# A change to a kernel

A Trainium2 kernel in raw Bass for eight cores. Each change is traced through the code before it is run; then its result is given, and at the end why.

## The inputs

From the reference program:

~~~python
kernel_name = 'mk_seq_preln_d1_jaxref_2048_480d27'
~~~

The reference program's inputs, by name, type and shape, before any split over the cores:

~~~text
L0_attn_u: float32 [1, 8192, 2048]
L0_attn_A_factors: float32 [8, 2, 2]
L0_attn_W_b_rank: float32 [2048, 64]
L0_attn_W_b_state: float32 [64, 256]
L0_attn_W_c_rank: float32 [256, 64]
L0_attn_W_c_model: float32 [64, 2048]
L0_attn_D_vec: float32 [2048]
L0_ffn_gate_w: int32 [8192, 2048]
L0_ffn_gate_scale: float32 [8192]
L0_ffn_up_w: int32 [8192, 2048]
L0_ffn_up_scale: float32 [8192]
L0_ffn_down_w: int32 [2048, 8192]
L0_ffn_down_scale: float32 [2048]
~~~

## The kernel

This version passes the check below. Parts that the changes do not touch are left out, as marked.

~~~python
import numpy as np
import concourse.bass as bass
import concourse.mybir as mybir
from concourse.bass_utils import run_bass_kernel_spmd
from contextlib import ExitStack
F32 = mybir.dt.float32
BF16 = mybir.dt.bfloat16
F16 = mybir.dt.float16
U8 = mybir.dt.uint8
AF = mybir.ActivationFunctionType
ALU = mybir.AluOpType
NCORE = 8
T = 1024
H = 512
KC = 16
D = 2048
NG = 4
NP = 8
UG = 3 * NP
NU = NG * UG
WB = NP * 128
NX = 8
NR = 3
NW = 3
EPS = 1e-5
def build_nc():
    nc = bass.Bass("TRN2", target_bir_lowering=False)
    u_in = nc.dram_tensor("u_in", [D, T], F32, kind="ExternalInput")
    w_d = nc.dram_tensor("w_d", [NU, 128, 4 * WB], U8, kind="ExternalInput")
    wbr_d = nc.dram_tensor("wbr_d", [128, KC * 64], F32, kind="ExternalInput")
    wcmt_d = nc.dram_tensor("wcmt_d", [128, KC * 64], F32, kind="ExternalInput")
    wbs_d = nc.dram_tensor("wbs_d", [64, 256], F32, kind="ExternalInput")
    wcr_d = nc.dram_tensor("wcr_d", [128, 128], F32, kind="ExternalInput")
    wcm_d = nc.dram_tensor("wcm_d", [64, D], F32, kind="ExternalInput")
    dv_d = nc.dram_tensor("dv_d", [128, KC], F32, kind="ExternalInput")
    dvr_d = nc.dram_tensor("dvr_d", [1, D], F32, kind="ExternalInput")
    af_d = nc.dram_tensor("af_d", [1, 32], F32, kind="ExternalInput")
    gsc_d = nc.dram_tensor("gsc_d", [128, 64], F32, kind="ExternalInput")
    usc_d = nc.dram_tensor("usc_d", [128, 64], F32, kind="ExternalInput")
    dsc_d = nc.dram_tensor("dsc_d", [128, KC], F32, kind="ExternalInput")
    out_d = nc.dram_tensor("out_d", [D, T], F32, kind="ExternalOutput")
    ctx = ExitStack()
    sb = lambda name, shape, dt: ctx.enter_context(nc.sbuf_tensor(name, shape, dt))
    sem = lambda name: ctx.enter_context(nc.semaphore(name))
    with nc.sbuf_tensor("xln", [128, KC * T], BF16) as xln:
# ... lines 46 to 48 left out
    sbe = lambda name, shape, dt: early.enter_context(nc.sbuf_tensor(name, shape, dt))
    with nc.sbuf_tensor("xu", [128, 3 * T], F16) as xu:
        pass
    xsq = sbe("xsq", [128, 4 * T], BF16)
    t3c = sbe("t3c", [128, D], BF16)
    rowa = sbe("rowa", [3, T], F32)
    rowc = sbe("rowc", [3, T], F32)
    cf = sbe("cf", [128, 2 * T], F16)
    early.close()
    xt = sb("xt", [128, 3 * NP * H], F16)
# ... lines 59 to 69 left out
    with nc.sbuf_tensor("x_sb", [128, KC * T], F32) as x_sb:
        pass
    hb = sb("hb", [128, 7 * NP * H], BF16)
    sg_sb = sb("sg_sb", [128, 4 * H], F32)
    early = ExitStack()
    with nc.sbuf_tensor("wt_sb", [128, 8 * 128], BF16) as wt_sb:
        pass
    q0_sb = sbe("q0_sb", [64, 256], F32)
    q1_sb = sbe("q1_sb", [64, 256], F32)
    q2_sb = sbe("q2_sb", [64, 256], F32)
    qt_sb = sbe("qt_sb", [128, 128], F32)
    wcr_sb = sbe("wcr_sb", [128, 128], F32)
    onesf = sbe("onesf", [128, 128], F32)
    ident = sbe("ident", [128, 128], F32)
    identb = sbe("identb", [128, 128], BF16)
    identh = sbe("identh", [128, 128], F16)
    wbr_f = sbe("wbr_f", [128, KC * 64], F32)
    wcm_f = sbe("wcm_f", [128, KC * 64], F32)
    wsum = sbe("wsum", [128, 64], F32)
    r2b = sbe("r2b", [128, T], BF16)
    early.close()
    ts0 = sb("ts0", [128, 4 * H], F32)
    ts1 = sb("ts1", [128, 4 * H], F32)
    ts_sb = (ts0, ts1)
# ... lines 94 to 102 left out
    dv_sb = sb("dv_sb", [128, KC], F32)
    dvq = sb("dvq", [128, KC], F32)
    dsum = sb("dsum", [128, 2], F32)
    ndm = sb("ndm", [128, 2], F32)
    st6 = sb("st6", [128, 8 * 6], F32)
    sm = sb("sm", [128, 12 * 8], F32)
    rcol = sb("rcol", [128, 2 * 8], BF16)
    t3x = sb("t3x", [128, T], BF16)
    t3w = sb("t3w", [65, D], BF16)
    zx = sb("zx", [65, T], BF16)
# ... lines 113 to 116 left out
    bank = [ctx.enter_context(nc.psum_tensor(f"bank{i}", [128, T], F32)) for i in range(4)]
    PA, PQ, PX, PS = bank
    Y = (PX, PS)
    PB = ((bank[0][:, 0:H], bank[0][:, H:T], bank[1][:, 0:H], bank[1][:, H:T]),
# ... lines 121 to 123 left out
    wbr_in = sem("wbr_in")
    wcm_in = sem("wcm_in")
    att_in = sem("att_in")
    t3w_in = sem("t3w_in")
    t3c_in = sem("t3c_in")
    scl_in = sem("scl_in")
    raw_in = [sem(f"raw_in{i}") for i in range(NR)]
    ident_set = sem("ident_set")
    idents_cp = sem("idents_cp")
    ones_set = sem("ones_set")
    zero_set = sem("zero_set")
    bfly = sem("bfly")
    wbr_sum = sem("wbr_sum")
    wbr_mm = sem("wbr_mm")
    wbr_cent = sem("wbr_cent")
    wcm_sum = sem("wcm_sum")
    wcm_mm = sem("wcm_mm")
    wcm_cent = sem("wcm_cent")
    wq1_done = sem("wq1_done")
    wdv_done = sem("wdv_done")
    wdv_sum = sem("wdv_sum")
    wdv_mm = sem("wdv_mm")
    wdv_cent = sem("wdv_cent")
    dvc_done = sem("dvc_done")
    dsum_done = sem("dsum_done")
    dsum_mm = sem("dsum_mm")
# ... lines 150 to 154 left out
    qt_mm = sem("qt_mm")
# ... lines 156 to 164 left out
    rowa_cp = sem("rowa_cp")
    rowc_cp = sem("rowc_cp")
    g_mm = sem("g_mm")
    g2_cp = [sem("g2_cp0"), sem("g2_cp1")]
    zx_cp = sem("zx_cp")
# ... lines 170 to 173 left out
    stat = sem("stat")
# ... lines 175 to 179 left out
    wt_done = sem("wt_done")
    r1_mm = sem("r1_mm")
    r1_cp = sem("r1_cp")
    r2_mm = sem("r2_mm")
    r2_cp = sem("r2_cp")
    sx_mm = sem("sx_mm")
    t3x_done = sem("t3x_done")
    cf_done = sem("cf_done")
    xr_done = sem("xr_done")
# ... lines 189 to 230 left out
    def xk(k, lo=0, hi=T):
        return x_sb[:, k * T + lo:k * T + hi]
    def tile8(a):
        return a.rearrange("p (t c) -> p t c", t=8)
    def sm8(i):
        return sm[:, i * 8:(i + 1) * 8]
    def res_chunk(n):
        gr, what, j = unit(n)
        ci = NP * gr + j - 1
        return ci if what == 0 and 0 <= ci < KC else None
    def xlnk(k, lo=0, hi=T):
        return xln[:, k * T + lo:k * T + hi]
    def xhk(k):
        return xh[:, k * T:(k + 1) * T]
    def half(hh):
        return hh * H, (hh + 1) * H
    def unit(n):
        gr, i = divmod(n + 2, UG)
        if i < 2 * NP:
            return gr, i % 2, i // 2
        return gr, 2, i - 2 * NP
    def c11_count(n):
        gr, what, j = unit(n)
        return 2 * NP * gr + (NP if what == 2 else 0) + j
    def pair_tiles(gr, j):
        return 2 * NP * gr + j, 2 * NP * gr + NP + j
    A11, A12, A22, S3, S1, S2, S4 = range(7)
    def wblk(n, b):
        return w_sb[(n + 2) % NW][:, b * WB:(b + 1) * WB]
    def wk(n, b, k):
        return w_sb[(n + 2) % NW][:, b * WB + k * 128:b * WB + (k + 1) * 128]
    B11, T3, B21, B22, T1, T2, T4 = range(7)
    def hk(b, j):
        return hb[:, (b * NP + j) * H:(b * NP + j + 1) * H]
    def xk16(b, k):
        if b < T1:
            o = ((b // 2) * NP + k) * T + (b % 2) * H
            return xh[:, o:o + H]
        o = ((b - T1) * NP + k) * H
        return xt[:, o:o + H]
    def xall(b):
        if b < T1:
            v = xh[:, (b // 2) * NP * T:(b // 2 + 1) * NP * T]
            v = v.rearrange("p (k s) -> p k s", s=T)
            return v[:, :, (b % 2) * H:(b % 2 + 1) * H]
        v = xt[:, (b - T1) * NP * H:(b - T1 + 1) * NP * H]
        return v.rearrange("p (k s) -> p k s", s=H)
    C11, U2, P1, U3 = range(4)
    def ts(n, i):
        return ts_sb[n % 2][:, i * H:(i + 1) * H]
    def sg(i):
        return sg_sb[:, i * H:(i + 1) * H]
    with nc.Block() as blk:
        @blk.sync
        def _(y):
            y.dma_start(wbr_f[:, :], wbr_d[:, :]).then_inc(wbr_in, 16)
            y.dma_start(wcm_f[:, :], wcmt_d[:, :]).then_inc(wcm_in, 16)
            per = KC // NX
            for q in range(NX):
                y.dma_start(x_v[:, per * q:per * (q + 1), :],
                            u_v[:, per * q:per * (q + 1), :]).then_inc(x_in[q], 16)
            for u in range(NR):
                y.dma_start(raw_sb[u][:, :], w_d[u, :, :]).then_inc(raw_in[u], 16)
            for c in range(KC):
                y.wait_ge(x_in[c * NX // KC], 16)
                y.dma_start(out_v[:, c, :], xk(c)).then_inc(x1_st, 16)
            y.dma_start(xs[:, :], u_v[:, 0, :]).then_inc(xs_in, 16)
            for u in range(NR, NU):
                if u < NR + 2:
                    y.wait_ge(conv0, 4 * (u - NR + 1))
                else:
                    y.wait_ge(conv, 2 * (u - NR - 1))
                y.dma_start(raw_sb[u % NR][:, :], w_d[u, :, :]).then_inc(raw_in[u % NR], 16)
                ci = res_chunk(u - 6)
                if ci is not None and ci > 0:
                    y.wait_ge(res_st, 16 * ci)
                    y.dma_start(xs[:, :], u_v[:, ci, :]).then_inc(xs_in, 16)
            y.wait_ge(out_st[1], 32 * 4 * (NG - 1))
            y.wait_ge(h_done, 4 * NP * NG)
            for i in range(2):
                y.dma_start(sg_sb[:, 2 * i * H:2 * (i + 1) * H],
                            out_v[:, (i + 1) * NP - 1, :]).then_inc(last_in[i], 16)
            n = NU - 3
            y.wait_ge(c22_done, n + 1)
            y.dma_start(out_v[:, KC - 1, H:T], sg(3)).then_inc(last_st, 16)
            y.wait_ge(c11_rd, c11_count(n))
            y.dma_start(out_v[:, NP - 1, 0:H], sg(0)).then_inc(last_st, 16)
            y.wait_ge(c21_done, n + 1)
            y.dma_start(out_v[:, KC - 1, 0:H], sg(2)).then_inc(last_st, 16)
            y.wait_ge(c12_done, n + 1)
            y.dma_start(out_v[:, NP - 1, H:T], sg(1)).then_inc(last_st, 16)
            y.wait_ge(last_st, 64)
        @blk.gpsimd
        def _(g):
            g.dma_start(t3w[0:64, :], wcm_d[:, :]).then_inc(t3w_in, 16)
            g.dma_start(t3w[64:65, :], dvr_d[:, :]).then_inc(t3w_in, 16)
            g.dma_start(gs_sb[:, :], gsc_d[:, :]).then_inc(scl_in, 16)
            g.dma_start(us_sb[:, :], usc_d[:, :]).then_inc(scl_in, 16)
            g.dma_start(ds_sb[:, :], dsc_d[:, :]).then_inc(scl_in, 16)
            g.wait_ge(ones_set, 1)
            g.affine_select(ident[:, :], onesf[:, :], pattern=[[1, 128]], base=0,
                            channel_multiplier=-1, compare_op=ALU.is_equal,
                            fill=0.0).then_inc(ident_set, 1)
            g.wait_ge(zero_set, 1)
            g.dma_start(t3c[64:65, :], dvr_d[:, :]).then_inc(t3c_in, 16)
            qs = (q0_sb, q1_sb)
            def butterfly(lvl):
                a, b = 1 << lvl, 128 >> lvl
                def v4(q):
                    return q[:, :].rearrange("p (a i b) -> p a i b", a=a, i=2, b=b)
                def fac(i):
                    col = lvl * 4 + 2 * i
                    f = af_sb[:, col:col + 2].unsqueeze(1).unsqueeze(3)
                    return f.to_broadcast([64, a, 2, b])
                src, dst, tmp = v4(qs[lvl % 2]), v4(qs[(lvl + 1) % 2]), v4(q2_sb)
                if lvl > 0:
                    g.wait_ge(bfly, 3 * lvl)
                g.tensor_mul(dst, src[:, :, 0:1, :].to_broadcast([64, a, 2, b]), fac(0)).then_inc(bfly, 1)
                g.tensor_mul(tmp, src[:, :, 1:2, :].to_broadcast([64, a, 2, b]), fac(1)).then_inc(bfly, 1)
                g.wait_ge(bfly, 3 * lvl + 2)
                g.tensor_add(dst, dst, tmp).then_inc(bfly, 1)
            g.wait_ge(af_in, 32)
            for lvl in range(8):
                butterfly(lvl)
            g.wait_ge(x1_st, 16 * KC)
            for n in range(NU - 3):
                gr, what, c = unit(n)
                ci = res_chunk(n)
                if ci is not None:
                    if c == 0:
                        for i in range(2):
                            g.wait_ge(out_st[i], 32 * 4 * gr)
                    g.wait_ge(res_done, 2 * (ci + 1))
                    g.dma_start(out_v[:, ci, :], xs[:, :], accum_op=ALU.add).then_inc(res_st, 16)
                if what == 2:
                    if c == 0:
                        g.wait_ge(res_st, 16 * min(KC, NP * (gr + 1) - 1))
                    if gr > 0:
                        g.wait_ge(out_st[c % 2], 32 * ((gr - 1) * 4 + c // 2 + 1))
                    g.wait_ge(c11_rd, c11_count(n))
                    g.wait_ge(ds_done, 3 * (gr * NP + c + 1))
                    g.dma_start(out_v[:, c, :], ts_sb[n % 2][:, 0:2 * H],
                                accum_op=ALU.add).then_inc(out_st[c % 2], 16)
                    g.dma_start(out_v[:, NP + c, :], ts_sb[n % 2][:, 2 * H:4 * H],
                                accum_op=ALU.add).then_inc(out_st[c % 2], 16)
            for i in range(2):
                g.wait_ge(out_st[i], 32 * (NG * NP // 2 - i))
        @blk.tensor
        def _(t):
            t.wait_ge(ones_set, 1)
            t.wait_ge(wbr_sum, 1)
            t.matmul(PS[:, 0:64], onesf[:, :], wsum[:, :], start=True, stop=True).then_inc(wbr_mm, 1)
            t.wait_ge(wcm_sum, 1)
            t.matmul(PS[:, H:H + 64], onesf[:, :], wsum[:, :],
                     start=True, stop=True).then_inc(wcm_mm, 1)
            t.wait_ge(dsum_done, 2)
            t.matmul(PS[:, 64:66], onesf[:, :], dsum[:, :], start=True, stop=True).then_inc(dsum_mm, 1)
            t.wait_ge(wdv_sum, 1)
            t.matmul(PS[:, H + 64:H + 128], onesf[:, :], wsum[:, :],
                     start=True, stop=True).then_inc(wdv_mm, 1)
            def t3c_tiles(half_of):
                t.wait_ge(idents_cp, 2)
                t.wait_ge(wq1_done, 1)
                t.wait_ge(ndm_done, 1)
                t.wait_ge(wdv_cent, 1)
                if half_of > 0:
                    t.wait_ge(t3c_cp, half_of)
                for i in range(8):
                    k = 8 * half_of + i
                    mm = t.matmul(PS[0:64, i * 128:(i + 1) * 128], wb[:, k * 128 + 64:(k + 1) * 128],
                                  identb[:, :], start=True, stop=True)
                mm.then_inc(t3c_mm, 1)
            def gram():
                t.wait_ge(t3c_cp, 2)
                for k in range(KC):
                    w = wb[:, k * 128 + 64:(k + 1) * 128]
                    mm = t.matmul(PS[0:64, 0:64], w, w, start=(k == 0), stop=(k == KC - 1))
                mm.then_inc(m_mm, 1)
            def state_t():
                t.wait_ge(ident_set, 1)
                t.wait_ge(bfly, 24)
                t.matmul(PS[:, H:H + 64], q0_sb[:, 0:128], ident[0:64, 0:64],
                         start=True, stop=True)
                t.matmul(PS[:, H + 64:H + 128], q0_sb[:, 128:256], ident[0:64, 0:64],
                         start=True, stop=True).then_inc(qt_mm, 1)
            def state_g():
                t.wait_ge(att_in, 32)
                t.wait_ge(qt_cp, 1)
                t.matmul(PS[0:64, H:H + 64], qt_sb[:, 0:64], wcr_sb[:, 0:64],
                         start=True, stop=False)
                t.matmul(PS[0:64, H:H + 64], qt_sb[:, 64:128], wcr_sb[:, 64:128],
                         start=False, stop=True).then_inc(gw_mm, 1)
            def pass_b(k):
                for hh in range(2):
                    lo, hi = half(hh)
                    mm = t.matmul(PQ[:, lo:hi], wb[:, k * 128:(k + 1) * 128], xlnk(k, lo, hi),
                                  start=(k == 0), stop=(k == KC - 1))
                mm.then_inc(b_mm, 1)
            for k in range(KC):
# ... lines 430 to 432 left out
                if k == 0:
                    t.wait_ge(wbr_cent, 1)
                    t.wait_ge(dvc_done, 4)
                for hh in range(2):
                    lo, hi = half(hh)
                    mm = t.matmul(PA[:, lo:hi], wa[:, k * 128:(k + 1) * 128], xlnk(k, lo, hi),
                                  start=st, stop=sp)
# ... lines 440 to 443 left out
                    mm = t.matmul(PX[0:3, lo:hi], wc[:, k * 4:k * 4 + 3], xsq[:, sq + lo:sq + hi],
                                  start=st, stop=sp)
                mm.then_inc(c_mm, 1)
                if k == 4:
                    t3c_tiles(0)
                if k == 6:
                    t3c_tiles(1)
                if k == 8:
                    gram()
                if k == 10:
                    state_t()
                if k == 12:
                    state_g()
                if k >= 6:
                    pass_b(k - 6)
            for k in range(KC - 6, KC):
                pass_b(k)
            t.wait_ge(gw_cp, 2)
            t.wait_ge(m_cp, 1)
            for hh in range(2):
                lo, hi = half(hh)
                t.wait_ge(p1s_cp[hh], 1)
                t.matmul(PS[:, lo:hi], g_sb[:, :], p1_sb[:, lo:hi],
                         start=True, stop=True).then_inc(g_mm, 1)
            for hh in range(2):
                lo, hi = half(hh)
                t.wait_ge(g2_cp[hh], 1)
                t.matmul(PQ[0:64, lo:hi], m_sb[:, :], g2_sb[0:64, lo:hi], start=False, stop=True,
                         skip_group_check=True).then_inc(mg_mm, 1)
            t.wait_ge(rowa_cp, 1)
            t.wait_ge(rowc_cp, 1)
            for i in range(8):
                t.matmul(PA[:, i * 6:i * 6 + 3], rowa[:, i * 128:(i + 1) * 128],
                         ident[0:3, 0:3], start=True, stop=True)
                mm = t.matmul(PA[:, i * 6 + 3:i * 6 + 6], rowc[:, i * 128:(i + 1) * 128],
                              ident[0:3, 0:3], start=True, stop=True)
            mm.then_inc(st_mm, 1)
            t.wait_ge(e_done, 2)
            for i in range(8):
# ... lines 483 to 485 left out
            def spread(ps, of, mm_sem):
                for i in range(8):
                    mm = t.matmul(ps[:, i * 128:(i + 1) * 128], of(i), identb[:, :],
                                  start=True, stop=True)
                    if i == 3:
                        mm.then_inc(mm_sem, 1)
                mm.then_inc(mm_sem, 1)
            t.wait_ge(rc_done, 1)
            spread(PQ, lambda i: rcol[:, i:i + 1].to_broadcast([128, 128]), r1_mm)
            t.wait_ge(rc_done, 2)
            spread(PX, lambda i: rcol[:, 8 + i:9 + i].to_broadcast([128, 128]), r2_mm)
            t.wait_ge(wt_done, 3)
            spread(PS, lambda i: wt_sb[:, i * 128:(i + 1) * 128], sx_mm)
            t.wait_ge(t3c_in, 16)
            def ymm(k):
                t.wait_ge(xu_done, k + 1)
                if k == 0:
                    t.wait_ge(t3x_done, 3)
                    t.wait_ge(r2_cp, 2)
                if k >= 2:
                    t.wait_ge(xln_done, k - 1)
                for hh in range(2):
                    lo, hi = half(hh)
                    t.matmul(Y[k % 2][:, lo:hi], t3c[0:97, k * 128:(k + 1) * 128], t3x[0:97, lo:hi],
                             start=True, stop=False)
                    mm = t.matmul(Y[k % 2][:, lo:hi], identh[:, :],
                                  xu[:, (k % 3) * T + lo:(k % 3) * T + hi], start=False, stop=True)
                mm.then_inc(y_mm, 1)
            def std(k, u):
                for i in range(4):
                    lo, hi = half(i % 2)
                    b = (A11, A12, S3, A22)[2 * (i // 2) + k // NP]
                    mm = t.matmul(PB[u][i], wk(u - 2, b, k % NP), xh[:, k * T + lo:k * T + hi],
                                  start=(k == 0), stop=(k == KC - 1))
                    if k == KC - 1:
                        mm.then_inc((std_gate, std_up)[u], 1)
                return mm
# ... lines 523 to 536 left out
            for n in range(NU - 2):
                gr, what, j = unit(n)
                BA, BB, BC, BD = PB[n % 2]
# ... lines 540 to 616 left out
                mm.then_inc(p3_mm, 1)
        @blk.scalar
        def _(s):
            s.dma_start(af_sb[:, :], af_d[0:1, :].to_broadcast([64, 32])).then_inc(af_in, 16)
            s.dma_start(q0_sb[:, :], wbs_d[:, :]).then_inc(af_in, 16)
            s.dma_start(wcr_sb[:, :], wcr_d[:, :]).then_inc(att_in, 16)
            s.dma_start(dv_sb[:, :], dv_d[:, :]).then_inc(att_in, 16)
            s.wait_ge(ones_set, 3)
            for k in range(KC):
                s.wait_ge(x_in[k * NX // KC], 16)
                if k >= 4:
                    s.wait_ge(c_mm, k - 3)
                s.activation(xsq[:, (k % 4) * T:(k % 4 + 1) * T], xk(k),
                             AF.Square).then_inc(x_sq, 1)
                if k in (6, 8):
                    i = (k - 6) // 2
                    s.wait_ge(t3c_mm, i + 1)
                    s.copy(t3c[0:64, i * T:(i + 1) * T], PS[0:64, :]).then_inc(t3c_cp, 1)
            def convert0(u, b):
                s.wait_ge(raw_in[u], 16)
                s.activation(wblk(u - 2, b), raw_sb[u][:, b * WB:(b + 1) * WB], AF.Identity,
                             bias=n128[:, :]).then_inc(conv0, 1)
            def rstd(i, var_sem):
                s.wait_ge(var_sem, 1)
                s.activation(sm8(8 + i), sm8(3 if i == 0 else 7), AF.Ln,
                             bias=eps_sb[:, :]).then_inc(ln_done, 1)
                s.wait_ge(ln_done, i + 1)
                s.activation(sm8(10 + i), sm8(8 + i), AF.Exp, scale=-0.5).then_inc(r_done, 1)
            s.wait_ge(a_mm, KC)
            s.copy(p1_sb[:, 0:H], PA[0:64, 0:H]).then_inc(p1s_cp[0], 1)
            s.wait_ge(p1s_cp[1], 1)
            s.copy(rowa[:, :], PA[64:67, :]).then_inc(rowa_cp, 1)
            s.wait_ge(g_mm, 1)
            s.copy(g2_sb[:, 0:H], PS[:, 0:H]).then_inc(g2_cp[0], 1)
            convert0(0, 0)
            rstd(0, var1)
# ... lines 653 to 661 left out
            s.wait_ge(sx_mm, 2)
            s.copy(t3x[64:128, :], PS[64:128, :]).then_inc(t3x_done, 1)
            convert0(0, 3)
            s.copy(zx[0:64, :], g2_sb[0:64, :]).then_inc(zx_cp, 1)
            s.activation(zx[64:65, :], rowa[0:1, :], AF.Identity, scale=-1.0).then_inc(zx_cp, 1)
            for k in range(KC):
                s.wait_ge(y_mm, k + 1)
                s.copy(xhk(k), Y[k % 2][:, :]).then_inc(xln_done, 1)
                if k % 4 == 3:
                    convert0(1, k // 4)
            s.wait_ge(scl_in, 48)
            s.wait_ge(x1_st, 16 * KC)
            def convert(n, b):
                if b == 0:
                    s.wait_ge(raw_in[(n + 2) % NR], 16 * ((n + 2) // NR + 1))
                    if n >= NW:
                        s.wait_ge(p3_mm, n - NW + 1)
                    elif n == 1:
                        s.wait_ge(std_gate, 4)
                    elif n == 2:
                        s.wait_ge(std_up, 4)
                s.activation(w_sb[(n + 2) % NW][:, b * WB:(b + 2) * WB],
                             raw_sb[(n + 2) % NR][:, b * WB:(b + 2) * WB], AF.Identity,
                             bias=n128[:, :]).then_inc(conv, 1)
# ... lines 686 to 694 left out
            for n in range(NU - 2):
                gr, what, j = unit(n)
                BA = PB[n % 2][0]
# ... lines 698 to 730 left out
        def _(v):
# ... lines 732 to 738 left out
            wbr_v = wbr_f[:, :].rearrange("p (k r) -> p k r", r=64)
            wcm_v = wcm_f[:, :].rearrange("p (k r) -> p k r", r=64)
            v.memset(wa_v[:, :, 64:128], 0.0)
            v.memset(t3c[64:128, :], 0.0)
            v.drain()
            v.memset(sel[0:64, 0:1], 2.0 / D)
            v.memset(sel[64:128, 1:2], 1.0 / D)
            v.memset(wa_v[:, :, 64:65], 1.0 / D)
            v.memset(wc_v[:, :, 0:1], 1.0 / D)
            v.memset(t3c[96:97, :], 1.0)
            v.drain().then_inc(zero_set, 1)
            v.wait_ge(zero_set, 1)
            v.memset(sm8(0), 0.0).then_inc(ones_set, 2)
            def stack_sum(src, sem_of):
                v.tensor_reduce(wsum[:, :], src[:, :].rearrange("p (k r) -> p r k", r=64),
                                axis=mybir.AxisListType.X, op=ALU.add).then_inc(sem_of, 1)
            def centre(dst, src, lo, sem_of):
                v.scalar_tensor_tensor(dst, PS[:, lo:lo + 64].unsqueeze(1).to_broadcast([128, KC, 64]),
                                       -1.0 / D, src, ALU.mult, ALU.add).then_inc(sem_of, 1)
            def cast(k):
                v.wait_ge(x_in[k * NX // KC], 16)
                v.tensor_copy(xlnk(k), xk(k)).then_inc(x_cast, 1)
            v.wait_ge(wbr_in, 16)
            stack_sum(wbr_f, wbr_sum)
            v.wait_ge(wbr_mm, 1)
            centre(wa_v[:, :, 0:64], wbr_v, 0, wbr_cent)
            v.wait_ge(wcm_in, 16)
            stack_sum(wcm_f, wcm_sum)
            v.wait_ge(att_in, 32)
            v.tensor_mul(dvq[:, :], dv_sb[:, :], dv_sb[:, :])
            v.tensor_scalar_mul(wa_v[:, :, 65:66], dv_sb[:, :].unsqueeze(2), 1.0 / D).then_inc(dvc_done, 1)
            v.drain()
            v.tensor_scalar_mul(wa_v[:, :, 66:67], dvq[:, :].unsqueeze(2), 1.0 / D).then_inc(dvc_done, 1)
            v.wait_ge(wcm_mm, 1)
            centre(wcm_v, wcm_v, H, wcm_cent)
            v.wait_ge(dvc_done, 2)
            for i in range(2):
                v.tensor_copy(wc_v[:, :, 1 + i:2 + i], wa_v[:, :, 65 + i:66 + i]).then_inc(dvc_done, 1)
                v.tensor_reduce(dsum[:, i:i + 1], wa_v[:, :, 65 + i], axis=mybir.AxisListType.X,
                                op=ALU.add).then_inc(dsum_done, 1)
            v.wait_ge(wcm_cent, 1)
            v.tensor_copy(wb_v[:, :, 64:128], wcm_v).then_inc(wq1_done, 1)
            v.wait_ge(ident_set, 1)
            v.tensor_copy(identb[:, :], ident[:, :]).then_inc(idents_cp, 1)
            v.tensor_copy(identh[:, :], ident[:, :]).then_inc(idents_cp, 1)
            cast(0)
            v.wait_ge(wq1_done, 1)
            v.tensor_mul(wcm_v, wcm_v,
                         dv_sb[:, :].unsqueeze(2).to_broadcast([128, KC, 64])).then_inc(wdv_done, 1)
            cast(1)
            v.wait_ge(wdv_done, 1)
            stack_sum(wcm_f, wdv_sum)
            cast(2)
            v.wait_ge(dsum_mm, 1)
            v.tensor_scalar_mul(ndm[:, :], PS[:, 64:66], -1.0).then_inc(ndm_done, 1)
            v.wait_ge(wdv_mm, 1)
            centre(wb_v[:, :, 0:64], wcm_v, H + 64, wdv_cent)
            for k in range(3, KC):
                cast(k)
                if k == 11:
                    v.wait_ge(m_mm, 1)
                    v.tensor_scalar_mul(m_sb[:, :], PS[0:64, 0:64], 0.5).then_inc(m_cp, 1)
                if k == 12:
                    v.wait_ge(qt_mm, 1)
                    v.tensor_copy(qt_sb[:, :], PS[:, H:H + 128]).then_inc(qt_cp, 1)
            v.memset(wt_sb[:, :], 0.0).then_inc(zero_set, 1)
            v.wait_ge(gw_mm, 1)
            for i in range(2):
                v.tensor_copy(g_sb[:, i * 64:(i + 1) * 64], PS[0:64, H:H + 64]).then_inc(gw_cp, 1)
            v.wait_ge(a_mm, KC)
            v.tensor_copy(p1_sb[:, H:T], PA[0:64, H:T]).then_inc(p1s_cp[1], 1)
            v.wait_ge(c_mm, KC)
            v.tensor_copy(rowc[:, :], PX[0:3, :]).then_inc(rowc_cp, 1)
            v.wait_ge(g_mm, 2)
            v.tensor_copy(g2_sb[:, H:T], PS[:, H:T]).then_inc(g2_cp[1], 1)
            for hh in range(2):
                lo, hi = half(hh)
                v.wait_ge(g2_cp[hh], 1)
                v.wait_ge(mg_mm, hh + 1)
                v.tensor_mul(e_sb[:, lo:hi], PQ[:, lo:hi], g2_sb[:, lo:hi]).then_inc(e_done, 1)
            m0, e1, e2, s0, f1, f2 = [tile8(st6[:, :])[:, :, i] for i in range(6)]
            tok = PA[:, H:H + 16].rearrange("p (t c) -> p t c", t=8)
            gyy, gxy = tok[:, :, 0], tok[:, :, 1]
            zm, v1, vv, r1, r2 = sm8(1), sm8(3), sm8(7), sm8(10), sm8(11)
            a0, a1, a2, a3 = sm8(0), sm8(4), sm8(5), sm8(6)
            mu, mr = sm8(2), sm8(6)
            def after(i):
                v.wait_ge(stat, i)
            v.wait_ge(st_mm, 1)
            v.tensor_copy(st6[:, :], PA[:, 0:48]).then_inc(stat, 1)
            after(1)
            v.tensor_mul(a0, m0, m0).then_inc(stat, 1)
            v.scalar_tensor_tensor(zm, m0, ndm[:, 0:1], e1, ALU.mult, ALU.add).then_inc(stat, 1)
            v.scalar_tensor_tensor(a2, m0, ndm[:, 1:2], e2, ALU.mult, ALU.add).then_inc(stat, 1)
# ... lines 833 to 874 left out
            def coef(k):
                v.tensor_scalar(cf[:, (k % 2) * T:(k % 2 + 1) * T], r1b[:, :], dv_sb[:, k:k + 1], 1.0,
                                ALU.mult, ALU.add).then_inc(cf_done, 1)
            def xuk(k):
                return xu[:, (k % 3) * T:(k % 3 + 1) * T]
            v.wait_ge(r_done, 2)
            v.tensor_copy(rcol[:, 8:16], r2).then_inc(rc_done, 1)
            wt_v = tile8(wt_sb[:, :])
            v.wait_ge(zero_set, 2)
            v.tensor_mul(wt_v[:, :, 0:64], r1.unsqueeze(2).to_broadcast([128, 8, 64]),
                         r2.unsqueeze(2).to_broadcast([128, 8, 64])).then_inc(wt_done, 1)
            v.scalar_tensor_tensor(wt_v[:, :, 64:65], mr.unsqueeze(2), -1.0, r2.unsqueeze(2),
                                   ALU.mult, ALU.mult).then_inc(wt_done, 1)
            v.scalar_tensor_tensor(wt_v[:, :, 96:97], mu.unsqueeze(2), -1.0, r2.unsqueeze(2),
                                   ALU.mult, ALU.mult).then_inc(wt_done, 1)
            coef(0)
            v.wait_ge(r2_mm, 2)
            v.tensor_copy(r2b[:, H:T], PX[:, H:T]).then_inc(r2_cp, 1)
            v.wait_ge(r2_cp, 2)
            v.tensor_mul(xuk(0), xlnk(0), r2b[:, :]).then_inc(xr_done, 1)
            for hh in range(2):
                lo, hi = half(hh)
                v.wait_ge(sx_mm, hh + 1)
                v.tensor_mul(t3x[0:64, lo:hi], PS[0:64, lo:hi],
                             g2_sb[0:64, lo:hi]).then_inc(t3x_done, 1)
            for k in range(1, KC + 1):
# ... lines 901 to 911 left out
            def x_sum(o, a, op, b):
                v.tensor_tensor(xall(o), xall(a), xall(b), op).then_inc(xt_done, 1)
            def w_s1(n):
                v.wait_ge(conv, 2 * (n + 1))
                v.tensor_add(wblk(n, S1), wblk(n, S3), wblk(n, A22)).then_inc(s_done, 1)
            def w_s3(n):
                v.tensor_sub(wblk(n, S3), wblk(n, A11), wblk(n, S3)).then_inc(s_done, 1)
            def w_s2(n):
                v.wait_ge(s_done, 4 * n + 1)
                v.tensor_sub(wblk(n, S2), wblk(n, S1), wblk(n, A11)).then_inc(s_done, 1)
            def w_s4(n):
                v.wait_ge(s_done, 4 * n + 3)
                v.tensor_sub(wblk(n, S4), wblk(n, A12), wblk(n, S2)).then_inc(s_done, 1)
            def h_tile(o, j, src, m, i):
                v.scalar_tensor_tensor(hk(o, j), src, us_sb[:, m:m + 1], sg(i),
                                       ALU.mult, ALU.mult).then_inc(h_done, 1)
            def h_sums(gr, j):
                n0 = NP * gr + j
                v.wait_ge(h_done, 4 * (n0 + 1))
                v.tensor_sub(hk(T1, j), hk(T3, j), hk(B11, j)).then_inc(t_done, 1)
                v.tensor_sub(hk(T3, j), hk(B22, j), hk(T3, j)).then_inc(t_done, 1)
                v.wait_ge(t_done, 4 * n0 + 1)
                v.tensor_sub(hk(T2, j), hk(B22, j), hk(T1, j)).then_inc(t_done, 1)
                v.wait_ge(t_done, 4 * n0 + 3)
                v.tensor_sub(hk(T4, j), hk(B21, j), hk(T2, j)).then_inc(t_done, 1)
# ... lines 937 to 955 left out
            def last_add(o, src, c, sem_of):
                v.scalar_tensor_tensor(sg(o), src, ds_sb[:, c:c + 1], sg(o),
                                       ALU.mult, ALU.add).then_inc(sem_of, 1)
            def last_unit(n):
                BA, BB, BC, BD = PB[n % 2]
# ... lines 961 to 981 left out
            for n in range(NU - 2):
                gr, what, j = unit(n)
                BA, BB, BC, BD = PB[n % 2]
# ... lines 985 to 1054 left out
_NC_CACHE = None
def kernel(L0_attn_u, L0_attn_A_factors, L0_attn_W_b_rank, L0_attn_W_b_state,
# ... lines 1057 to 1065 left out
    def lobyte(a):
        return np.ascontiguousarray(
            a.view(np.uint8).reshape(a.shape + (4,))[..., 0])
    def blocks(a, rows, rows2, lo, mid, hi):
        def blk(r, lo, hi):
            return a[r * 128:(r + 1) * 128, lo:hi].reshape(128, NP, 128).transpose(2, 1, 0)
        four = [blk(rows, lo, mid), blk(rows, mid, hi), blk(rows2, mid, hi), blk(rows2, lo, mid)]
        return np.stack(four, axis=1).reshape(128, 4 * WB)
# ... lines 1074 to 1100 left out
    if _NC_CACHE is None:
        _NC_CACHE = build_nc()
# ... lines 1103 to 1119 left out
~~~

## The check

Each version is built for the chip and then run in the instruction-level simulator with its race detector on. The run must end, and the outputs must be finite and agree with the reference within bounds. A version can fail by a data race, a semaphore race, a deadlock, NaN or inf, wrong values, a read of memory that it has not written, or a refusal by the build. The simulator fills memory that was never written with NaN and refuses most reads of bytes that still belong to an earlier tile. The race detector takes semaphore waits and drains, with what follows from them, as order. Queue order serves between TensorE's matmuls and transposes, except in the row-tile case below; on another engine it does not order a compute instruction's write after an earlier compute instruction's read, whatever the distance. It also counts as data races, when nothing orders them, two engines on one PSUM bank and 32-partition quadrant, reads included; two matmuls from different row tiles of one tiling mode into one bank and quadrant; and two Pool instructions in which different Q7 cores both read or both write the same 16 partitions, the cores being counted from each operand's start partition. A wait on an engine's compute instruction covers its earlier compute instructions. Most reads of SBUF or PSUM bytes last written under another tensor's name are refused, padding included.

## Change 1, to the kernel above

~~~diff
--- before.py
+++ after.py
@@ -23,6 +23,7 @@
 NR = 3
 NW = 3
 EPS = 1e-5
+LAG = 7
 def build_nc():
     nc = bass.Bass("TRN2", target_bir_lowering=False)
     u_in = nc.dram_tensor("u_in", [D, T], F32, kind="ExternalInput")
@@ -51,8 +52,7 @@
         pass
     xsq = sbe("xsq", [128, 4 * T], BF16)
     t3c = sbe("t3c", [128, D], BF16)
-    rowa = sbe("rowa", [3, T], F32)
-    rowc = sbe("rowc", [3, T], F32)
+    rows = sbe("rows", [35, T], F32)
     cf = sbe("cf", [128, 2 * T], F16)
     early.close()
     xt = sb("xt", [128, 3 * NP * H], F16)
@@ -72,8 +72,6 @@
     hb = sb("hb", [128, 7 * NP * H], BF16)
     sg_sb = sb("sg_sb", [128, 4 * H], F32)
     early = ExitStack()
-    with nc.sbuf_tensor("wt_sb", [128, 8 * 128], BF16) as wt_sb:
-        pass
     q0_sb = sbe("q0_sb", [64, 256], F32)
     q1_sb = sbe("q1_sb", [64, 256], F32)
     q2_sb = sbe("q2_sb", [64, 256], F32)
@@ -87,6 +85,7 @@
     wcm_f = sbe("wcm_f", [128, KC * 64], F32)
     wsum = sbe("wsum", [128, 64], F32)
     r2b = sbe("r2b", [128, T], BF16)
+    wt_sb = sbe("wt_sb", [128, 8 * 64], BF16)
     early.close()
     ts0 = sb("ts0", [128, 4 * H], F32)
     ts1 = sb("ts1", [128, 4 * H], F32)
@@ -104,9 +103,9 @@
     dvq = sb("dvq", [128, KC], F32)
     dsum = sb("dsum", [128, 2], F32)
     ndm = sb("ndm", [128, 2], F32)
-    st6 = sb("st6", [128, 8 * 6], F32)
+    st6 = sb("st6", [128, 8 * 35], F32)
     sm = sb("sm", [128, 12 * 8], F32)
-    rcol = sb("rcol", [128, 2 * 8], BF16)
+    rcol = sb("rcol", [128, 3 * 8], BF16)
     t3x = sb("t3x", [128, T], BF16)
     t3w = sb("t3w", [65, D], BF16)
     zx = sb("zx", [65, T], BF16)
@@ -124,6 +123,7 @@
     wbr_in = sem("wbr_in")
     wcm_in = sem("wcm_in")
     att_in = sem("att_in")
+    dv_in = sem("dv_in")
     t3w_in = sem("t3w_in")
     t3c_in = sem("t3c_in")
     scl_in = sem("scl_in")
@@ -132,6 +132,7 @@
     idents_cp = sem("idents_cp")
     ones_set = sem("ones_set")
     zero_set = sem("zero_set")
+    wt_zero = sem("wt_zero")
     bfly = sem("bfly")
     wbr_sum = sem("wbr_sum")
     wbr_mm = sem("wbr_mm")
@@ -182,6 +183,7 @@
     r1_cp = sem("r1_cp")
     r2_mm = sem("r2_mm")
     r2_cp = sem("r2_cp")
+    sa_mm = sem("sa_mm")
     sx_mm = sem("sx_mm")
     t3x_done = sem("t3x_done")
     cf_done = sem("cf_done")
@@ -284,11 +286,12 @@
         @blk.sync
         def _(y):
             y.dma_start(wbr_f[:, :], wbr_d[:, :]).then_inc(wbr_in, 16)
-            y.dma_start(wcm_f[:, :], wcmt_d[:, :]).then_inc(wcm_in, 16)
             per = KC // NX
             for q in range(NX):
                 y.dma_start(x_v[:, per * q:per * (q + 1), :],
                             u_v[:, per * q:per * (q + 1), :]).then_inc(x_in[q], 16)
+                if q == 0:
+                    y.dma_start(wcm_f[:, :], wcmt_d[:, :]).then_inc(wcm_in, 16)
             for u in range(NR):
                 y.dma_start(raw_sb[u][:, :], w_d[u, :, :]).then_inc(raw_in[u], 16)
             for c in range(KC):
@@ -322,16 +325,18 @@
             y.wait_ge(last_st, 64)
         @blk.gpsimd
         def _(g):
-            g.dma_start(t3w[0:64, :], wcm_d[:, :]).then_inc(t3w_in, 16)
-            g.dma_start(t3w[64:65, :], dvr_d[:, :]).then_inc(t3w_in, 16)
+            g.memset(t3c[64:128, :], 0.0).then_inc(zero_set, 1)
+            g.wait_ge(zero_set, 1)
+            g.memset(t3c[96:97, :], 1.0).then_inc(zero_set, 1)
+            g.memset(rows[:, :], 0.0).then_inc(zero_set, 1)
             g.dma_start(gs_sb[:, :], gsc_d[:, :]).then_inc(scl_in, 16)
             g.dma_start(us_sb[:, :], usc_d[:, :]).then_inc(scl_in, 16)
             g.dma_start(ds_sb[:, :], dsc_d[:, :]).then_inc(scl_in, 16)
             g.wait_ge(ones_set, 1)
+            g.wait_ge(zero_set, 3)
             g.affine_select(ident[:, :], onesf[:, :], pattern=[[1, 128]], base=0,
                             channel_multiplier=-1, compare_op=ALU.is_equal,
                             fill=0.0).then_inc(ident_set, 1)
-            g.wait_ge(zero_set, 1)
             g.dma_start(t3c[64:65, :], dvr_d[:, :]).then_inc(t3c_in, 16)
             qs = (q0_sb, q1_sb)
             def butterfly(lvl):
@@ -352,6 +357,9 @@
             g.wait_ge(af_in, 32)
             for lvl in range(8):
                 butterfly(lvl)
+            g.dma_start(t3w[0:64, :], wcm_d[:, :]).then_inc(t3w_in, 16)
+            g.dma_start(t3w[64:65, :], dvr_d[:, :]).then_inc(t3w_in, 16)
+            g.memset(wt_sb[:, :], 0.0).then_inc(wt_zero, 1)
             g.wait_ge(x1_st, 16 * KC)
             for n in range(NU - 3):
                 gr, what, c = unit(n)
@@ -380,14 +388,17 @@
             t.wait_ge(ones_set, 1)
             t.wait_ge(wbr_sum, 1)
             t.matmul(PS[:, 0:64], onesf[:, :], wsum[:, :], start=True, stop=True).then_inc(wbr_mm, 1)
-            t.wait_ge(wcm_sum, 1)
-            t.matmul(PS[:, H:H + 64], onesf[:, :], wsum[:, :],
-                     start=True, stop=True).then_inc(wcm_mm, 1)
-            t.wait_ge(dsum_done, 2)
-            t.matmul(PS[:, 64:66], onesf[:, :], dsum[:, :], start=True, stop=True).then_inc(dsum_mm, 1)
-            t.wait_ge(wdv_sum, 1)
-            t.matmul(PS[:, H + 64:H + 128], onesf[:, :], wsum[:, :],
-                     start=True, stop=True).then_inc(wdv_mm, 1)
+            def wcm_mean():
+                t.wait_ge(wcm_sum, 1)
+                t.matmul(PS[:, H:H + 64], onesf[:, :], wsum[:, :],
+                         start=True, stop=True).then_inc(wcm_mm, 1)
+            def wdv_mean():
+                t.wait_ge(dsum_done, 2)
+                t.matmul(PS[:, 64:66], onesf[:, :], dsum[:, :],
+                         start=True, stop=True).then_inc(dsum_mm, 1)
+                t.wait_ge(wdv_sum, 1)
+                t.matmul(PS[:, H + 64:H + 128], onesf[:, :], wsum[:, :],
+                         start=True, stop=True).then_inc(wdv_mm, 1)
             def t3c_tiles(half_of):
                 t.wait_ge(idents_cp, 2)
                 t.wait_ge(wq1_done, 1)
@@ -414,7 +425,7 @@
                 t.matmul(PS[:, H + 64:H + 128], q0_sb[:, 128:256], ident[0:64, 0:64],
                          start=True, stop=True).then_inc(qt_mm, 1)
             def state_g():
-                t.wait_ge(att_in, 32)
+                t.wait_ge(att_in, 16)
                 t.wait_ge(qt_cp, 1)
                 t.matmul(PS[0:64, H:H + 64], qt_sb[:, 0:64], wcr_sb[:, 0:64],
                          start=True, stop=False)
@@ -433,6 +444,8 @@
                 if k == 0:
                     t.wait_ge(wbr_cent, 1)
                     t.wait_ge(dvc_done, 4)
+                if k == LAG:
+                    t.wait_ge(wdv_cent, 1)
                 for hh in range(2):
                     lo, hi = half(hh)
                     mm = t.matmul(PA[:, lo:hi], wa[:, k * 128:(k + 1) * 128], xlnk(k, lo, hi),
@@ -444,19 +457,23 @@
                     mm = t.matmul(PX[0:3, lo:hi], wc[:, k * 4:k * 4 + 3], xsq[:, sq + lo:sq + hi],
                                   start=st, stop=sp)
                 mm.then_inc(c_mm, 1)
-                if k == 4:
+                if k == 1:
+                    wcm_mean()
+                if k == 5:
+                    wdv_mean()
+                if k == 7:
                     t3c_tiles(0)
-                if k == 6:
+                if k == 9:
                     t3c_tiles(1)
-                if k == 8:
+                if k == 11:
                     gram()
-                if k == 10:
+                if k == 12:
                     state_t()
-                if k == 12:
+                if k == 14:
                     state_g()
-                if k >= 6:
-                    pass_b(k - 6)
-            for k in range(KC - 6, KC):
+                if k >= LAG:
+                    pass_b(k - LAG)
+            for k in range(KC - LAG, KC - 5):
                 pass_b(k)
             t.wait_ge(gw_cp, 2)
             t.wait_ge(m_cp, 1)
@@ -465,6 +482,8 @@
                 t.wait_ge(p1s_cp[hh], 1)
                 t.matmul(PS[:, lo:hi], g_sb[:, :], p1_sb[:, lo:hi],
                          start=True, stop=True).then_inc(g_mm, 1)
+            for k in range(KC - 5, KC):
+                pass_b(k)
             for hh in range(2):
                 lo, hi = half(hh)
                 t.wait_ge(g2_cp[hh], 1)
@@ -473,10 +492,8 @@
             t.wait_ge(rowa_cp, 1)
             t.wait_ge(rowc_cp, 1)
             for i in range(8):
-                t.matmul(PA[:, i * 6:i * 6 + 3], rowa[:, i * 128:(i + 1) * 128],
-                         ident[0:3, 0:3], start=True, stop=True)
-                mm = t.matmul(PA[:, i * 6 + 3:i * 6 + 6], rowc[:, i * 128:(i + 1) * 128],
-                              ident[0:3, 0:3], start=True, stop=True)
+                mm = t.matmul(PA[:, i * 35:(i + 1) * 35], rows[:, i * 128:(i + 1) * 128],
+                              ident[0:35, 0:35], start=True, stop=True)
             mm.then_inc(st_mm, 1)
             t.wait_ge(e_done, 2)
             for i in range(8):
@@ -494,8 +511,10 @@
             spread(PQ, lambda i: rcol[:, i:i + 1].to_broadcast([128, 128]), r1_mm)
             t.wait_ge(rc_done, 2)
             spread(PX, lambda i: rcol[:, 8 + i:9 + i].to_broadcast([128, 128]), r2_mm)
+            t.wait_ge(wt_done, 1)
+            spread(PS[0:64, :], lambda i: rcol[:, 16 + i:17 + i].to_broadcast([128, 64]), sa_mm)
             t.wait_ge(wt_done, 3)
-            spread(PS, lambda i: wt_sb[:, i * 128:(i + 1) * 128], sx_mm)
+            spread(PS[64:128, :], lambda i: wt_sb[:, i * 64:(i + 1) * 64], sx_mm)
             t.wait_ge(t3c_in, 16)
             def ymm(k):
                 t.wait_ge(xu_done, k + 1)
@@ -617,10 +636,10 @@
                 mm.then_inc(p3_mm, 1)
         @blk.scalar
         def _(s):
+            s.dma_start(dv_sb[:, :], dv_d[:, :]).then_inc(dv_in, 16)
             s.dma_start(af_sb[:, :], af_d[0:1, :].to_broadcast([64, 32])).then_inc(af_in, 16)
             s.dma_start(q0_sb[:, :], wbs_d[:, :]).then_inc(af_in, 16)
             s.dma_start(wcr_sb[:, :], wcr_d[:, :]).then_inc(att_in, 16)
-            s.dma_start(dv_sb[:, :], dv_d[:, :]).then_inc(att_in, 16)
             s.wait_ge(ones_set, 3)
             for k in range(KC):
                 s.wait_ge(x_in[k * NX // KC], 16)
@@ -628,8 +647,8 @@
                     s.wait_ge(c_mm, k - 3)
                 s.activation(xsq[:, (k % 4) * T:(k % 4 + 1) * T], xk(k),
                              AF.Square).then_inc(x_sq, 1)
-                if k in (6, 8):
-                    i = (k - 6) // 2
+                if k in (9, 11):
+                    i = (k - 9) // 2
                     s.wait_ge(t3c_mm, i + 1)
                     s.copy(t3c[0:64, i * T:(i + 1) * T], PS[0:64, :]).then_inc(t3c_cp, 1)
             def convert0(u, b):
@@ -645,7 +664,7 @@
             s.wait_ge(a_mm, KC)
             s.copy(p1_sb[:, 0:H], PA[0:64, 0:H]).then_inc(p1s_cp[0], 1)
             s.wait_ge(p1s_cp[1], 1)
-            s.copy(rowa[:, :], PA[64:67, :]).then_inc(rowa_cp, 1)
+            s.copy(rows[0:3, :], PA[64:67, :]).then_inc(rowa_cp, 1)
             s.wait_ge(g_mm, 1)
             s.copy(g2_sb[:, 0:H], PS[:, 0:H]).then_inc(g2_cp[0], 1)
             convert0(0, 0)
@@ -663,7 +682,7 @@
             s.copy(t3x[64:128, :], PS[64:128, :]).then_inc(t3x_done, 1)
             convert0(0, 3)
             s.copy(zx[0:64, :], g2_sb[0:64, :]).then_inc(zx_cp, 1)
-            s.activation(zx[64:65, :], rowa[0:1, :], AF.Identity, scale=-1.0).then_inc(zx_cp, 1)
+            s.activation(zx[64:65, :], rows[0:1, :], AF.Identity, scale=-1.0).then_inc(zx_cp, 1)
             for k in range(KC):
                 s.wait_ge(y_mm, k + 1)
                 s.copy(xhk(k), Y[k % 2][:, :]).then_inc(xln_done, 1)
@@ -739,16 +758,12 @@
             wbr_v = wbr_f[:, :].rearrange("p (k r) -> p k r", r=64)
             wcm_v = wcm_f[:, :].rearrange("p (k r) -> p k r", r=64)
             v.memset(wa_v[:, :, 64:128], 0.0)
-            v.memset(t3c[64:128, :], 0.0)
             v.drain()
             v.memset(sel[0:64, 0:1], 2.0 / D)
             v.memset(sel[64:128, 1:2], 1.0 / D)
             v.memset(wa_v[:, :, 64:65], 1.0 / D)
             v.memset(wc_v[:, :, 0:1], 1.0 / D)
-            v.memset(t3c[96:97, :], 1.0)
-            v.drain().then_inc(zero_set, 1)
-            v.wait_ge(zero_set, 1)
-            v.memset(sm8(0), 0.0).then_inc(ones_set, 2)
+            v.drain().then_inc(ones_set, 2)
             def stack_sum(src, sem_of):
                 v.tensor_reduce(wsum[:, :], src[:, :].rearrange("p (k r) -> p r k", r=64),
                                 axis=mybir.AxisListType.X, op=ALU.add).then_inc(sem_of, 1)
@@ -758,57 +773,59 @@
             def cast(k):
                 v.wait_ge(x_in[k * NX // KC], 16)
                 v.tensor_copy(xlnk(k), xk(k)).then_inc(x_cast, 1)
-            v.wait_ge(wbr_in, 16)
-            stack_sum(wbr_f, wbr_sum)
-            v.wait_ge(wbr_mm, 1)
-            centre(wa_v[:, :, 0:64], wbr_v, 0, wbr_cent)
-            v.wait_ge(wcm_in, 16)
-            stack_sum(wcm_f, wcm_sum)
-            v.wait_ge(att_in, 32)
+            v.wait_ge(dv_in, 16)
             v.tensor_mul(dvq[:, :], dv_sb[:, :], dv_sb[:, :])
             v.tensor_scalar_mul(wa_v[:, :, 65:66], dv_sb[:, :].unsqueeze(2), 1.0 / D).then_inc(dvc_done, 1)
             v.drain()
             v.tensor_scalar_mul(wa_v[:, :, 66:67], dvq[:, :].unsqueeze(2), 1.0 / D).then_inc(dvc_done, 1)
-            v.wait_ge(wcm_mm, 1)
-            centre(wcm_v, wcm_v, H, wcm_cent)
+            v.wait_ge(wbr_in, 16)
+            stack_sum(wbr_f, wbr_sum)
             v.wait_ge(dvc_done, 2)
             for i in range(2):
                 v.tensor_copy(wc_v[:, :, 1 + i:2 + i], wa_v[:, :, 65 + i:66 + i]).then_inc(dvc_done, 1)
                 v.tensor_reduce(dsum[:, i:i + 1], wa_v[:, :, 65 + i], axis=mybir.AxisListType.X,
                                 op=ALU.add).then_inc(dsum_done, 1)
-            v.wait_ge(wcm_cent, 1)
-            v.tensor_copy(wb_v[:, :, 64:128], wcm_v).then_inc(wq1_done, 1)
+            v.wait_ge(wbr_mm, 1)
+            centre(wa_v[:, :, 0:64], wbr_v, 0, wbr_cent)
             v.wait_ge(ident_set, 1)
             v.tensor_copy(identb[:, :], ident[:, :]).then_inc(idents_cp, 1)
             v.tensor_copy(identh[:, :], ident[:, :]).then_inc(idents_cp, 1)
             cast(0)
+            cast(1)
+            v.wait_ge(wcm_in, 16)
+            stack_sum(wcm_f, wcm_sum)
+            cast(2)
+            v.wait_ge(wcm_mm, 1)
+            centre(wcm_v, wcm_v, H, wcm_cent)
+            cast(3)
+            v.wait_ge(wcm_cent, 1)
+            v.tensor_copy(wb_v[:, :, 64:128], wcm_v).then_inc(wq1_done, 1)
             v.wait_ge(wq1_done, 1)
             v.tensor_mul(wcm_v, wcm_v,
                          dv_sb[:, :].unsqueeze(2).to_broadcast([128, KC, 64])).then_inc(wdv_done, 1)
-            cast(1)
+            cast(4)
             v.wait_ge(wdv_done, 1)
             stack_sum(wcm_f, wdv_sum)
-            cast(2)
+            cast(5)
             v.wait_ge(dsum_mm, 1)
             v.tensor_scalar_mul(ndm[:, :], PS[:, 64:66], -1.0).then_inc(ndm_done, 1)
             v.wait_ge(wdv_mm, 1)
             centre(wb_v[:, :, 0:64], wcm_v, H + 64, wdv_cent)
-            for k in range(3, KC):
+            for k in range(6, KC):
                 cast(k)
-                if k == 11:
+                if k == 13:
                     v.wait_ge(m_mm, 1)
                     v.tensor_scalar_mul(m_sb[:, :], PS[0:64, 0:64], 0.5).then_inc(m_cp, 1)
-                if k == 12:
+                if k == 14:
                     v.wait_ge(qt_mm, 1)
                     v.tensor_copy(qt_sb[:, :], PS[:, H:H + 128]).then_inc(qt_cp, 1)
-            v.memset(wt_sb[:, :], 0.0).then_inc(zero_set, 1)
             v.wait_ge(gw_mm, 1)
             for i in range(2):
                 v.tensor_copy(g_sb[:, i * 64:(i + 1) * 64], PS[0:64, H:H + 64]).then_inc(gw_cp, 1)
             v.wait_ge(a_mm, KC)
             v.tensor_copy(p1_sb[:, H:T], PA[0:64, H:T]).then_inc(p1s_cp[1], 1)
             v.wait_ge(c_mm, KC)
-            v.tensor_copy(rowc[:, :], PX[0:3, :]).then_inc(rowc_cp, 1)
+            v.tensor_copy(rows[32:35, :], PX[0:3, :]).then_inc(rowc_cp, 1)
             v.wait_ge(g_mm, 2)
             v.tensor_copy(g2_sb[:, H:T], PS[:, H:T]).then_inc(g2_cp[1], 1)
             for hh in range(2):
@@ -816,7 +833,7 @@
                 v.wait_ge(g2_cp[hh], 1)
                 v.wait_ge(mg_mm, hh + 1)
                 v.tensor_mul(e_sb[:, lo:hi], PQ[:, lo:hi], g2_sb[:, lo:hi]).then_inc(e_done, 1)
-            m0, e1, e2, s0, f1, f2 = [tile8(st6[:, :])[:, :, i] for i in range(6)]
+            m0, e1, e2, s0, f1, f2 = [tile8(st6[:, :])[:, :, i] for i in (0, 1, 2, 32, 33, 34)]
             tok = PA[:, H:H + 16].rearrange("p (t c) -> p t c", t=8)
             gyy, gxy = tok[:, :, 0], tok[:, :, 1]
             zm, v1, vv, r1, r2 = sm8(1), sm8(3), sm8(7), sm8(10), sm8(11)
@@ -825,7 +842,7 @@
             def after(i):
                 v.wait_ge(stat, i)
             v.wait_ge(st_mm, 1)
-            v.tensor_copy(st6[:, :], PA[:, 0:48]).then_inc(stat, 1)
+            v.tensor_copy(st6[:, :], PA[:, 0:280]).then_inc(stat, 1)
             after(1)
             v.tensor_mul(a0, m0, m0).then_inc(stat, 1)
             v.scalar_tensor_tensor(zm, m0, ndm[:, 0:1], e1, ALU.mult, ALU.add).then_inc(stat, 1)
@@ -877,24 +894,23 @@
                                 ALU.mult, ALU.add).then_inc(cf_done, 1)
             def xuk(k):
                 return xu[:, (k % 3) * T:(k % 3 + 1) * T]
+            coef(0)
             v.wait_ge(r_done, 2)
             v.tensor_copy(rcol[:, 8:16], r2).then_inc(rc_done, 1)
+            v.tensor_mul(rcol[:, 16:24], r1, r2).then_inc(wt_done, 1)
             wt_v = tile8(wt_sb[:, :])
-            v.wait_ge(zero_set, 2)
-            v.tensor_mul(wt_v[:, :, 0:64], r1.unsqueeze(2).to_broadcast([128, 8, 64]),
-                         r2.unsqueeze(2).to_broadcast([128, 8, 64])).then_inc(wt_done, 1)
-            v.scalar_tensor_tensor(wt_v[:, :, 64:65], mr.unsqueeze(2), -1.0, r2.unsqueeze(2),
+            v.wait_ge(wt_zero, 1)
+            v.scalar_tensor_tensor(wt_v[:, :, 0:1], mr.unsqueeze(2), -1.0, r2.unsqueeze(2),
                                    ALU.mult, ALU.mult).then_inc(wt_done, 1)
-            v.scalar_tensor_tensor(wt_v[:, :, 96:97], mu.unsqueeze(2), -1.0, r2.unsqueeze(2),
+            v.scalar_tensor_tensor(wt_v[:, :, 32:33], mu.unsqueeze(2), -1.0, r2.unsqueeze(2),
                                    ALU.mult, ALU.mult).then_inc(wt_done, 1)
-            coef(0)
             v.wait_ge(r2_mm, 2)
             v.tensor_copy(r2b[:, H:T], PX[:, H:T]).then_inc(r2_cp, 1)
             v.wait_ge(r2_cp, 2)
             v.tensor_mul(xuk(0), xlnk(0), r2b[:, :]).then_inc(xr_done, 1)
             for hh in range(2):
                 lo, hi = half(hh)
-                v.wait_ge(sx_mm, hh + 1)
+                v.wait_ge(sa_mm, hh + 1)
                 v.tensor_mul(t3x[0:64, lo:hi], PS[0:64, lo:hi],
                              g2_sb[0:64, lo:hi]).then_inc(t3x_done, 1)
             for k in range(1, KC + 1):
~~~

### Trace

1. The diff, hunk by hunk.
- `LAG = 7` is a new constant for the pass_b delay.
- `rowa` and `rowc` merge into `rows` [35, T] F32, before `cf`.
- `wt_sb` leaves the place it shared with `q0_sb`/`q1_sb`, shrinks to [128, 512] BF16 and becomes the last `sbe` tensor before `ts0`/`ts1`.
- `st6` grows to 8*35 columns and `rcol` to 24.
- New semaphores are `dv_in`, `wt_zero` and `sa_mm`.
- Sync: the `wcm_f` load moves behind x chunk 0.
- Pool: it takes the t3c memsets, the `rows` memset and the `wt_sb` memset; the t3w loads move behind the butterfly.
- TensorE: `wcm_mean` runs at k=1, `wdv_mean` at k=5, t3c_tiles at 7/9, gram at 11, state_t at 12, state_g at 14. Five pass_b calls move behind the G matmuls. There is one 35-row transpose per i, and the spread into PS is split 0:64 / 64:128.
- ScalarE: dv load first, t3c copies at k=9/11, rows names.
- VectorE: reordered prologue, `sm8(0)` memset gone, `coef(0)` earlier, new wt columns.

2. First overlay. Before: xsq 8192 + t3c 4096 + rowa 4096 + rowc 4096 + cf 4096 = 24576 bytes. xt is 3*8*512*2 = 24576. Now the early group is 20480, which stays under xt. Later xt writes follow `xln_done`, which the y matmuls feed; those have consumed t3c and, through xu, cf. This group closes.

3. Second overlay, in bytes per partition from its base. q0, q1, q2 end at 3072; qt 3584; wcr 4096; onesf 4608; ident 5120; identb 5376; identh 5632; wbr_f 9728; wcm_f 13824; wsum 14080; r2b 16128. The old group ended there, since wt_sb lay on q0/q1. The new `wt_sb = sbe("wt_sb", [128, 8 * 64], BF16)` takes 16128 to 17152.
After `early.close()` come `ts0` and `ts1`, each 4*512*4 = 8192, so they end at 16384. The old group fitted with 256 bytes to spare; the new one overhangs by 768 bytes. The overlay idiom (allocate, close, allocate again at the same base) puts whatever `sb` allocates after ts1 at 16384. So wt_sb columns 128 to 511 share bytes with that tensor or tensors.

4. Which tensors are those? Their declarations are in lines left out (94 to 102), directly after `ts_sb = (ts0, ts1)` and before `dv_sb`. Names used but declared only in left-out lines include gs_sb, us_sb, ds_sb, af_sb, n128, eps_sb, sel, wa, wb, wc, p1_sb, g2_sb, g_sb, m_sb, e_sb, r1b, xs, raw_sb and w_sb. Could one of them tolerate the overlap? Candidates are tested against `g.memset(wt_sb[:, :], 0.0).then_inc(wt_zero, 1)`, which follows the butterfly and waits for nothing else.
- gs_sb/us_sb/ds_sb: loaded by Pool DMAs whose `scl_in` Pool never awaits, so they are unordered with the memset, and overwritten.
- n128/eps_sb: ScalarE reads them in convert0 and rstd, not ordered against that memset.
- wa/wb/wc: TensorE reads them during the k loop, also unordered.
- p1_sb, g2_sb, e_sb, r1b: written by ScalarE or VectorE with no wait on `wt_zero` beforehand.
- xs: `y.dma_start(xs[:, :], u_v[:, 0, :])` follows only x_in waits, so it is unordered too.
Only a tensor first written after `sx_mm` would be harmless, for example a later weight slot. That remains possible but does not fit the position before small constants. The suspicion stays open toward failure.

5. Pool start. Memset t3c[64:128] raises zero_set to 1, which is awaited before t3c[96:97]. That matters because the operands start at 64 and 96, so different cores serve partition 96. The rows memset covers partitions 0 to 34, disjoint from 96. `g.wait_ge(zero_set, 3)` precedes the affine_select and the t3c[64:65] DMA. This is ordered.

6. rows. The memset is before ident_set; VectorE waits ident_set before cast(0), TensorE follows the casts, and ScalarE's `a_mm` wait inherits it. ScalarE writes 0:3 and VectorE 32:35, starting on quadrants. The matmul reads 35 partitions after rowa_cp and rowc_cp; rows 3 to 31 are zero under the same name. Outputs reach column 280, inside one 512-column bank; tok sits in the other bank. st6 indices 0,1,2,32,33,34 agree with stride 35.

7. VectorE/TensorE lockstep. wcm_mean at k=1 needs casts 0 and 1, both before `stack_sum(wcm_f, wcm_sum)`. wdv_mean at k=5 needs cast(5), which precedes `v.wait_ge(dsum_mm, 1)`; dsum_done is earlier. `wsum` is rewritten only after wbr_mm, then wcm_mm. In PS, wbr_cent is awaited at k=0 before columns 64:66, and wdv_sum follows wcm_cent before H+64. No cycle.

8. Middle trips. t3c_tiles(0) at k=7 waits wdv_cent and ndm_done, which precede cast(6). ScalarE at k=9 does its square first, then waits t3c_mm 1; TensorE at k=9 waits t3c_cp 1. At k=11 ScalarE waits t3c_mm 2 and gram waits t3c_cp 2. VectorE casts 13, then waits m_mm; casts 14, then waits qt_mm from state_t at 12; state_g at 14 waits qt_cp. All make progress.

9. pass_b covers 0..8 in the loop, 9..10 next, 11..15 after G; mg still follows them all. The G matmuls use PS, a different bank from PQ.

10. Spread. rcol[:, 16:24] is written with wt_done 1; TensorE waits 1, then 3. The sa matmuls write PS partitions 0:64 and sx writes 64:128; VectorE's reads on the lower quadrants run beside TensorE's writes on the upper ones. The Trainium skill's PSUM page states collisions per bank and 32-partition quadrant, so these are clear. ymm waits t3x_done 3.

11. `coef(0)` now precedes the r_done 2 wait. Its r1b wait would be in left-out lines (833 to 874), so nothing is concluded. The `sm8(0)` columns of the removed memset are still written by `v.tensor_mul(a0, m0, m0)`.

12. Weighing: everything but the overlay closes. The 768-byte overhang lets the Pool memset and the wt_v writes land in a tensor declared after ts1, and nearly every candidate meets an unordered access. The forecast is a data race first, with a read of bytes under another name as the runner-up; a pass needs a late-written neighbour there.

Verdict before the run: it fails with a data race (chance of passing: 33 in 100).

### Result

The version failed with a data race.

~~~text
RaceCondition: Single-core race (core 0)
WRITE(wt_sb) without proper synchronization with prior op WRITE(raw0) that updates raw_in0 to 16, but this WRITE only waited on raw_in0 >= 0. The prior op is SDMA packets on HWDGE queue of SP (qSPDynamicHW) engines 0,1,2,3,4,5,6,7,8,9,10,11,12,13,14,15 (#10 on engine 0).
Prior Instruction I-56 :  SP DMACopy out=[dt.uint8@raw0_set:[[4096, 128], [1, 4096]]] in=[dt.uint8@w_d_set:[[4096, 128], [1, 4096]]] queue=qSPDynamicHW mode=Copy oob_is_err=True cce_op=AluOpType.bypass single_packet=False ant_dge_precooked=True  update:S[raw_in0]+=16
Current Instruction I-376 :  PL Memset out=[dt.bfloat16@wt_sb_set:[[512, 128], [1, 512]]] mode=Const constant=0  update:S[wt_zero]++1
~~~

## Trying a fix

Step 3 found this fault and step 4 left the neighbour open: `raw0`, filled by SP's I-56, is the tensor under the overhang that Pool's `wt_sb` memset I-376 overwrites. The repair needs 1024 dead bytes inside the group; `q1_sb` offers exactly those after the butterfly.

~~~diff
--- before.py
+++ after.py
@@ -74,4 +74,6 @@
     early = ExitStack()
     q0_sb = sbe("q0_sb", [64, 256], F32)
+    with nc.sbuf_tensor("wt_sb", [128, 8 * 64], BF16) as wt_sb:
+        pass
     q1_sb = sbe("q1_sb", [64, 256], F32)
     q2_sb = sbe("q2_sb", [64, 256], F32)
@@ -86,5 +88,4 @@
     wsum = sbe("wsum", [128, 64], F32)
     r2b = sbe("r2b", [128, T], BF16)
-    wt_sb = sbe("wt_sb", [128, 8 * 64], BF16)
     early.close()
     ts0 = sb("ts0", [128, 4 * H], F32)
~~~

The group ends at 16128 again, under 16384. `wt_sb` takes bytes 1024 to 2048, so `q0_sb`, which `state_t` reads, stays clear. The last reads of `q1_sb` are the level 7 multiplies, and Pool waits for `bfly` 23 before its last add, so the memset follows them. The main remaining risk is the earlier `coef(0)`, whose order after the `r1b` copies likely rests on left-out lines. A pass is more likely than not. Chance of passing: 80 in 100.

The patched version passed the check.

The pass confirms that `wt_sb` in the bytes of `q1_sb` meets neither `raw0` nor an unordered access in the simulator; the patched version was not run on a chip. This cures the fault: the group ends under `ts1` again, and no wait is added, since Pool's own `bfly` waits already cover every access to `q1_sb`. Of the change, only the place of its own that it gave `wt_sb` is given up. The `coef(0)` doubt rested on left-out lines, and no race showed there.

## Why change 1 failed

The rule that decides the case is the overlay's arithmetic: a group closed before `ts0` and `ts1` are allocated must fit in their 16384 bytes, or its tail shares bytes with what comes next. Here that is `raw0`, and no wait of Pool before the memset follows `raw_in[0]`, so the load and the memset are not ordered. In the starting kernel the group ended at 16128, `wt_sb` lay on `q0_sb` and `q1_sb`, and VectorE's memset came after its own `qt_mm` wait.

A chip could be harmed, depending on the timing: if `raw0` starts where `ts1` ends, a memset landing after the load and before `convert0(0, 0)` zeroes 768 of that block's 1024 weight bytes per partition, and a load landing after the memset overwrites the zeros in `wt_sb`. Not run on a chip.

The trace in hindsight. The forecast was right. Step 3 decided it, and a recount agrees with its numbers. Step 4 rested on left-out declarations: it listed `raw_sb` among the candidates but did not test it, and step 12's "nearly every candidate" was a guess. Its remark that a weight slot does not fit that position had no printed line behind it, and `raw0`, a large weight buffer, does lie there. Step 12's "everything but the overlay closes" also goes further than step 11, which left `coef(0)` open. One sentence of step 4 is too strong: "Only a tensor first written after `sx_mm` would be harmless" leaves out a tensor already finished with, such as `af_sb`, whose last printed reads Pool's `bfly` wait covers before the memset. The message settles that doubt: the victim is `raw0`, and the partner is SP's first load of it. The trace named no second fault, and the patched version leaves the other changed places alone, so its pass supports steps 5 to 10 in the simulator only. Step 11's `coef(0)` doubt rested on left-out lines; that pass met no race there.

To carry over. When a tensor moves within an overlay that closes before later tensors are allocated, add up the overlay in bytes against the tensors that re-cover it; any excess falls on what is declared next, which is safe only if the accesses of the two tensors are ordered and neither overwrites bytes that the other has still to read.
